# A change to a kernel

A Trainium2 kernel in raw Bass. Each change is traced through the code before it is run; then its result is given, and at the end why.

## The inputs

From the reference program:

~~~python
kernel_name = 'mk_dlrm_tower_d1_rec_r8_1a6e3d'
~~~

The reference program's inputs, by name, type and shape:

~~~text
r_dense_x: float32 [2048, 128]
ids: int32 [2048, 26]
tbl_0: float32 [1250, 128]
tbl_1: float32 [1250, 128]
tbl_2: float32 [1000, 128]
tbl_3: float32 [1000, 128]
tbl_4: float32 [1000, 128]
tbl_5: float32 [1000, 128]
tbl_6: float32 [1250, 128]
tbl_7: float32 [125000, 128]
tbl_8: float32 [12500, 128]
tbl_9: float32 [1000, 128]
tbl_10: float32 [1250, 128]
tbl_11: float32 [12500, 128]
tbl_12: float32 [1000, 128]
tbl_13: float32 [1250, 128]
tbl_14: float32 [12500, 128]
tbl_15: float32 [1250, 128]
tbl_16: float32 [12500, 128]
tbl_17: float32 [1000, 128]
tbl_18: float32 [12500, 128]
tbl_19: float32 [12500, 128]
tbl_20: float32 [12500, 128]
tbl_21: float32 [1000, 128]
tbl_22: float32 [1250, 128]
tbl_23: float32 [1250, 128]
tbl_24: float32 [1000, 128]
tbl_25: float32 [1000, 128]
W_top1: float32 [479, 512]
b_top1: float32 [512]
W_top2: float32 [512, 256]
b_top2: float32 [256]
W_top3: float32 [256, 1]
~~~

## The kernel

This version passes the check below. Parts that the changes do not touch are left out, as marked.

~~~python
import concourse.bass as bass
from concourse import mybir
from contextlib import ExitStack
import math
def diagonals(features):
    wide = features - 1
    half = wide // 2
    short = (half - 1) // 3
    split = 2 * short + 1
    first = [1, short + 1, split + 1]
    rest = [(half + 1, 0, half), (split, 0, half), (split, half, half)]
    return [[(n * wide, first[c] + n, 0, wide) for n in range(short)] + [(short * wide, *rest[c])] for c in range(3)]
def pairs(features):
    out = []
    for chunk in diagonals(features):
        for _, d, first, rows in chunk:
            for i in range(first, first + rows):
                a, b = i, i + d
                if b >= features:
                    a, b = i + 1, b - features
                out.append((min(a, b), max(a, b)))
    return out
def dlrm_tower_kernel(nc, x_t, ids_g, ids_h, gathered, held, often, w1, b1, w2, b2, w3, out):
# ... lines 24 to 27 left out
    ALU = mybir.AluOpType
    ACT = mybir.ActivationFunctionType
    UC = x_t.shape[1]
    UNITS, NH = ids_h.shape[0], ids_h.shape[1] // UC - 1
    D = gathered[0].shape[1]
    B = UNITS * UC
    NG = len(gathered)
    F = NG + 1 + NH
    DENSE = F - 1
    EXTRA = NH
    TILE = 128
    UNIT = UC // TILE
    S = 4
    SIDES = 2
    PAIR = S // SIDES
    FP = -(-F // 4) * 4
    M = PAIR * FP
    SIDE = 128 // SIDES
    FR = F + 1
    ROWS_UP = SIDE * (SIDES - 1) + M
    BANK = 512
    GB = 8
    BATCHES = UC // S // GB
    HALF = BATCHES // UNIT
    GROUPS = UC // S
    PAIRS = F * (F - 1) // 2
    ZC = 3
    ZR = PAIRS // ZC
    CHUNKS = diagonals(F)
    H1, H2 = w1.shape[1], w2.shape[1]
    N1, N2 = H1 // 128, H2 // 128
    HR = held.shape[0]
    HC = held.shape[1] // (NH * D)
    EC = often.shape[1] // D
    PC = 4
    PIECES = HC // PC
    SLOTS = NH + 1
    PER_ROW = 2
    AHEAD = 2
    DIRECT = 2
    BANKS = [(f, min(4, NG - f)) for f in range(0, NG, 4)]
    NB = len(BANKS)
    RING = 3
    GRING = 2
    HOTS = 4
    OFTEN = EXTRA_UNITS
    assert UNIT == 2 and N1 == 4 and N2 == 2 and NH % PER_ROW == 0
    assert ZC * ZR == PAIRS and HR == 128 and PC * PIECES == HC and GB * M <= BANK and FR <= FP
    assert min(OFTEN, default=2) >= 1
    def is_last(j):
        return j == UNITS - 1
    def merged(*spans):
        at = [(start + (end - start) * (n + 0.5) / len(steps), m, n, step)
              for m, (steps, start, end) in enumerate(spans) for n, step in enumerate(steps)]
        return [step for *_, step in sorted(at)]
    HELD_BACK = [("l1", n) for n in range(N1)] + [("l2", n) for n in range(N2)]
    def tables_of(i):
        return list(range(NH)) + ([EXTRA] if i in OFTEN else [])
    def pieces_of(o):
        chunks = EC if o == EXTRA else HC
        return [(c, min(PC, chunks - c)) for c in range(0, chunks, PC)]
    def bank_count(i, w):
        first, count = BANKS[w]
        return count - 1 if i in OFTEN and first + count == NG else count
    def hot_steps(o):
        return [("hot", (o, q)) for q in range(len(pieces_of(o)))]
    def steps(i):
        later, last = i > 0, is_last(i)
        rows = [("rows", w) for w in range(UNIT * NB)]
# ... lines 97 to 101 left out
        l2 = [("l2", n) for n in range(N2)] + [("weigh", 0)] if whole else []
# ... lines 103 to 105 left out
        after = {o: [] for o in tables}
# ... lines 107 to 131 left out
    def closes_bank(o):
        return o % 2 == 1 or o == EXTRA
# ... lines 134 to 137 left out
        for kind, k in plan[i]:
# ... lines 139 to 151 left out
    def pieces_by(i):
        return sum(len(pieces_of(o)) for u in range(i) for o in tables_of(u))
    def last_piece(i, o):
        return hot_nth[i, o, len(pieces_of(o)) - 1]
    ctx = ExitStack()
    with ctx:
        placed_at = {}
        def sb(name, shape, dt):
            placed_at[name] = -(-nc.sbuf_base // 32) * 32
            return ctx.enter_context(nc.sbuf_tensor(name, shape, dt))
        def sem(name):
            return ctx.enter_context(nc.semaphore(name))
        gram = sb("gram", [ROWS_UP, PAIR, F, GROUPS], fp32)
        z_h = sb("z_h", [ZR, ZC, UC], f32r)
        z_l = sb("z_l", [ZR, ZC, UC], f32r)
        h1_h = sb("h1_h", [128, N1, UC], f32r)
        h1_x = sb("h1_x", [128, 2, UC], fp32)
        h2 = nc.alloc_sbuf_tensor_at("h2", [128, N2, UC], fp32, offset=placed_at["z_h"])
        y = nc.alloc_sbuf_tensor_at("y", [1, UC], fp32, offset=placed_at["h1_x"])
        def raw_and_low(name, shape, raw_shape=None, raw_name=None):
            low = sb(name, shape, f32r)
            return nc.alloc_sbuf_tensor_at(raw_name or name[:-1] + "raw", raw_shape or shape, fp32,
                                           offset=placed_at[name]), low
        idx = sb("idx", [128, B // TILE, NG], i32)
        emb = sb("emb", [128, UNIT, NG, D], fp32)
        z_raw, h1_l = raw_and_low("h1_l", [128, N1, UC], [ZR, ZC, UC], "z_raw")
        dense = sb("dense", [128, UC], fp32)
        ident = sb("ident", [128, 128], fp32)
        row_ids = sb("row_ids", [HR, HC + EC], i32)
        ids_row = sb("ids_row", [128, SLOTS, UC], i32)
        hot = sb("hot", [HR, HOTS, PC, UC], f32r)
        late = {}
        late_at = placed_at["hot"]
        for name, shape, dt in (("z_raw", [ZR, ZC, UC], fp32), ("z_h", [ZR, ZC, UC], f32r), ("z_l", [ZR, ZC, UC], f32r),
                                ("den_h", [128, S, GROUPS], f32r), ("den_l", [128, S, GROUPS], f32r),
                                ("weigh", [128, 2, UC], fp32), ("y", [1, UC], fp32)):
            late[name] = nc.alloc_sbuf_tensor_at("late_" + name, shape, dt, offset=late_at)
            late_at += 4 * math.prod(shape[1:])
        assert late_at <= placed_at["hot"] + 4 * HOTS * PC * UC
        held_h = sb("held_h", [HR, NH, HC, D], f32r)
        held_raw, held_l = raw_and_low("held_l", [HR, NH, HC, D])
        if OFTEN:
            often_h = sb("often_h", [HR, EC, D], f32r)
            often_raw, often_l = raw_and_low("often_l", [HR, EC, D])
        feat = sb("feat", [128, UC, FP], fp32)
        den_h = sb("den_h", [128, S, GROUPS], f32r)
        den_l = sb("den_l", [128, S, GROUPS], f32r)
        w1z_h = sb("w1z_h", [ZR, ZC, H1], f32r)
        w1z_raw, w1z_l = raw_and_low("w1z_l", [ZR, ZC, H1])
        w1d_h = sb("w1d_h", [128, H1], f32r)
        w1d_raw, w1d_l = raw_and_low("w1d_l", [128, H1])
        w2_h = sb("w2_h", [128, N1, H2], f32r)
        w2_raw, w2_l = raw_and_low("w2_l", [128, N1, H2])
        w3_sb = sb("w3_sb", [128, N2], fp32)
        ones = sb("ones", [128, 1], fp32)
        b1_sb = sb("b1_sb", [128, N1], fp32)
        b2_sb = sb("b2_sb", [128, N2], fp32)
        weight_parts = [tuple(w[:, c, :] for w in (w1z_raw, w1z_h, w1z_l)) for c in range(ZC)]
        weight_parts += [tuple(w[:] for w in (w1d_raw, w1d_h, w1d_l))]
        weight_parts += [tuple(w[:, c:c + 2, :] for w in (w2_raw, w2_h, w2_l)) for c in range(0, N1, 2)]
        NW = len(weight_parts)
        products_dram = nc.dram_tensor("products_dram", [2, S, FR, F, GROUPS], fp32)
        def ps(name, shape):
            return ctx.enter_context(nc.psum_tensor(name, shape, fp32))
# ... lines 216 to 227 left out
        weights_in = sem("weights_in")
        small_in = sem("small_in")
# ... lines 230 to 248 left out
        dense_high = sem("dense_high")
        dense_low = sem("dense_low")
        z_in = [sem(f"z_in{c}") for c in range(ZC)]
        z_high = sem("z_high")
        z_low = sem("z_low")
        l1_done = sem("l1_done")
        h1_full = sem("h1_full")
        h1_high = sem("h1_high")
        h1_low = sem("h1_low")
        l2_done = sem("l2_done")
        h2_made = sem("h2_made")
        first_weighed = sem("first_weighed")
        weighed = sem("weighed")
        l3_done = sem("l3_done")
        y_made = sem("y_made")
        y_out = sem("y_out")
        block = ctx.enter_context(nc.Block())
        def reached(eng, s, value):
            if value > 0:
                eng.wait_ge(s, value)
        def copied_out(eng, i, *bank):
            eng.wait_ge(act_out, copy_nth[i, *bank] + 1)
        last_bank = {("l1", 0): (ps_feat, 0), ("l1", 1): (ps_feat, 1), ("l1", 2): (ps_feat, 2), ("l1", 3): (ps_gram, 0),
                     ("l2", 0): (ps_gram, 1), ("l2", 1): (ps_mix, 1), ("l3", 0): (ps_rows, 0)}
        mix = {("l1", 0): 0, ("l1", 1): 1, ("l1", 2): 0, ("l1", 3): 1, ("l2", 0): 0, ("l2", 1): 1, ("l3", 0): 0}
        def bank_of(j, kind, k):
            bank, slot = last_bank[kind, k] if is_last(j) else (ps_mix, mix[kind, k])
            return bank[:, slot, 0:UC]
        def products_out(eng, nth):
            reached(eng, gram_act, nth + 1)
        def products_copy(i, b):
            src = ps_gram[0:ROWS_UP, (i * BATCHES + b) % GRING, 0:GB * M].rearrange("p (g s f) -> p s f g", g=GB, f=FP)[:, :, 0:F, :]
            return gram[:, :, :, b * GB:(b + 1) * GB], src
        def slot_of(i, bank):
            return ring_nth[i, *bank] % RING
        def feature_bank(i, kind, k):
            if kind == "rows":
                h, first, n = k // NB, BANKS[k % NB][0], bank_count(i, k % NB)
                src = ps_feat[:, slot_of(i, (kind, k)), 0:n * TILE].rearrange("d (f b) -> d b f", f=n)
                return src, slice(first, first + n), slice(h * TILE, (h + 1) * TILE)
            if kind == "held" and 2 * k == EXTRA:
                return ps_feat[:, slot_of(i, (kind, k)), 0:UC].unsqueeze(2), slice(NG - 1, NG), slice(0, UC)
            if kind == "held":
                src = ps_feat[:, slot_of(i, (kind, k)), 0:2 * UC].rearrange("d (f b) -> d b f", f=2)
                return src, slice(NG + 2 * k, NG + 2 * k + 2), slice(0, UC)
            return dense[:].unsqueeze(2), slice(DENSE, DENSE + 1), slice(0, UC)
        def z_of(j):
            return (late["z_raw"], late["z_h"], late["z_l"]) if is_last(j) else (z_raw, z_h, z_l)
        def dense_of(j):
            return (late["den_h"], late["den_l"]) if is_last(j) else (den_h, den_l)
        def weigh_of(j):
            return late["weigh"] if j == UNITS - 2 else h1_x
        def y_of(j):
            return late["y"] if j == UNITS - 2 else y
        def dense_cols():
            return dense[:].rearrange("d (g s) -> d s g", s=S)
        def load_table(eng, o):
            eng.dma_start(held_raw[:, o, :, :], held[:, o * HC * D:(o + 1) * HC * D].rearrange("p (c d) -> p c d", c=HC)
                          ).then_inc(held_in[o], 16)
        def store_products(eng, i, which):
            for s in which:
                side, within = divmod(s, PAIR)
                row = side * SIDE + within * FP
                eng.dma_start(products_dram[i % 2, s, :, :, :], gram[row:row + FR, within, :, :]).then_inc(gram_stored, 16)
        def load_pairs(eng, i, which):
            for c, chunk in enumerate(CHUNKS):
                for p, d, row, rows in chunk[which]:
                    at = (i % 2) * S * FR * F * GROUPS + (row * (F + 1) + d) * GROUPS
                    eng.dma_start(z_of(i)[0][p:p + rows, c, :],
                                  bass.AP(products_dram, at, [[(F + 1) * GROUPS, rows], [FR * F * GROUPS, S], [1, GROUPS]])
                                  ).then_inc(z_in[c], 16)
        @block.sync
        def _(sp):
            def weights():
                for c in range(ZC):
                    sp.dma_start(w1z_raw[:, c, :], w1[c * ZR:(c + 1) * ZR, :]).then_inc(weights_in, 16)
                sp.dma_start(w1d_raw[:], w1[PAIRS:PAIRS + D, :]).then_inc(weights_in, 16)
                sp.dma_start(w2_raw[:], w2.rearrange("(c p) n -> p c n", p=128)).then_inc(weights_in, 16)
                sp.dma_start(w3_sb[:], w3[:, :]).then_inc(small_in, 16)
                sp.dma_start(b1_sb[:], b1[:, :]).then_inc(small_in, 16)
                sp.dma_start(b2_sb[:], b2[:, :]).then_inc(small_in, 16)
            def load_dense(i):
                reached(sp, dense_low, i)
                sp.dma_start(dense[:], x_t[i * D:(i + 1) * D, :]).then_inc(dense_in, 16)
            def load_ids_rows(i, p):
                first, end = p * PER_ROW, min((p + 1) * PER_ROW, SLOTS)
                users = [u for u in range(i) if end - 1 in tables_of(u)]
                if users:
                    sp.wait_ge(hot_made, last_piece(users[-1], end - 1) + 1)
                sp.dma_start(ids_row[:, first:end, :].rearrange("q o b -> q (o b)"),
                             ids_h[i:i + 1, first * UC:end * UC].to_broadcast([128, (end - first) * UC])
                             ).then_inc(ids_row_in[p], 16)
            def products_through_dram(i):
                sp.wait_ge(gram_act, (i + 1) * BATCHES)
                store_products(sp, i, range(S // 2) if is_last(i) else range(S))
                sp.wait_ge(gram_stored, (i + 1) * S * 16)
                if is_last(i):
                    sp.wait_ge(hot_used, len(hot_nth))
                else:
                    reached(sp, l2_done, i * N2)
                load_pairs(sp, i, slice(0, 3) if is_last(i) else slice(None))
            def store_y(j):
                sp.wait_ge(y_made, j + 1)
                sp.dma_start(out[:, j * UC:(j + 1) * UC], y_of(j)[:]).then_inc(y_out, 16)
            sp.dma_start(idx[:, 0:UNIT, :], ids_g[:, 0:UNIT, :]).then_inc(first_ids_in, 16)
            load_ids_rows(0, 0)
            sp.wait_ge(held_in[0], 16)
            for o in range(AHEAD, NH):
                if o % PER_ROW == 0:
                    load_ids_rows(0, o // PER_ROW)
                load_table(sp, o)
                if o == AHEAD:
                    sp.dma_start(idx[:, UNIT:, :], ids_g[:, UNIT:, :]).then_inc(other_ids_in, 16)
            load_dense(0)
            for i in range(UNITS):
                if i == 0:
                    weights()
                    if OFTEN:
                        sp.dma_start(often_raw[:], often.rearrange("p (c d) -> p c d", c=EC)).then_inc(often_in, 16)
                if not is_last(i):
                    for p in range(NH // PER_ROW):
                        load_ids_rows(i + 1, p)
                    if i + 1 in OFTEN:
                        load_ids_rows(i + 1, NH // PER_ROW)
                    load_dense(i + 1)
                if i > 0 and not is_last(i):
                    store_y(i - 1)
                products_through_dram(i)
            store_y(UNITS - 2)
            store_y(UNITS - 1)
            sp.wait_ge(y_out, 16 * UNITS)
        @block.gpsimd
        def _(pool):
            nc.gpsimd.iota(row_ids[:, 0:HC], pattern=[[1, HC]], base=0, channel_multiplier=HC).then_inc(numbered, 1)
            nc.gpsimd.iota(row_ids[:, HC:], pattern=[[1, EC]], base=0, channel_multiplier=EC).then_inc(numbered, 1)
            pool.wait_ge(cleared, 1)
            nc.gpsimd.affine_select(out=ident[:], in_=ident[:], compare_op=ALU.not_equal, fill=1.0, base=0,
                                    pattern=[[-1, 128]], channel_multiplier=1).then_inc(numbered, 1)
            def gather(i):
                for h in range(UNIT):
                    for w, (first, _) in enumerate(BANKS):
                        count = bank_count(i, w)
                        reached(pool, rows_full, (i - 1) * UNIT * NB + h * NB + w + 1)
                        for f in range(first, first + count):
                            table = gathered[f]
                            pool.indirect_dma_start(
                                emb[:, h, f, :], None, table,
                                bass.IndirectOffsetOnAxis(
                                    ap=idx[:, i * UNIT + h, f:f + 1].bitcast(u32), axis=0),
                            ).then_inc(rows_in[h][w], 16)
            pool.wait_ge(first_ids_in, 16)
            gather(0)
            pool.wait_ge(other_ids_in, 16)
            for i in range(1, UNITS):
                gather(i)
        @block.tensor
        def _(pe):
            def bank_free(i, bank):
                nth = ring_nth[i, *bank] - RING
                if nth >= 0:
                    copied_out(pe, *ring_bank[nth])
            def rows(i, k):
                h, w = k // NB, k % NB
                first, count = BANKS[w][0], bank_count(i, w)
                bank_free(i, ("rows", k))
                pe.wait_ge(rows_in[h][w], 16 * sum(bank_count(u, w) for u in range(i + 1)))
                for f in range(count):
                    ins = nc.tensor.transpose(ps_feat[:, slot_of(i, ("rows", k)), f * TILE:(f + 1) * TILE],
                                              emb[:, h, first + f, :], ident[:])
                ins.then_inc(rows_full, 1)
            def table(i, o):
                if o % 2 == 0:
                    bank_free(i, ("held", o // 2))
                if o == EXTRA:
                    if i == min(OFTEN):
                        pe.wait_ge(often_split, 1)
                    high, low = often_h, often_l
                else:
                    if i == 0:
                        pe.wait_ge(held_split, o + 1)
                    high, low = held_h[:, o, :, :], held_l[:, o, :, :]
                dst = ps_feat[:, slot_of(i, ("held", o // 2)), (o % 2) * UC:(o % 2 + 1) * UC]
                pieces = pieces_of(o)
                for q, (first, count) in enumerate(pieces):
                    n = hot_nth[i, o, q]
                    pe.wait_ge(hot_made, n + 1)
                    for c in range(count):
                        moving = hot[:, n % HOTS, c, :]
# ... lines 437 to 440 left out
            def products(i, b):
                if b % HALF == 0:
                    if i == 0:
                        pe.wait_ge(held_split, NH)
                    h = b // HALF
                    pe.wait_ge(act_out, max(n for (u, kind, k), n in copy_nth.items()
                                            if u == i and (kind != "rows" or k // NB <= h)) + 1)
                nth = i * BATCHES + b
                products_out(pe, nth - GRING)
                for g in range(GB):
                    for side in range(SIDES):
                        b0 = (b * GB + g) * S + side * PAIR
                        two = feat[:, b0:b0 + PAIR, :].rearrange("d s f -> d (s f)")
                        ins = nc.tensor.matmul(ps_gram[side * SIDE:side * SIDE + M, nth % GRING, g * M:(g + 1) * M],
                                               two, two, start=True, stop=True)
                ins.then_inc(gram_done, 1)
            def three(w_high, w_low, v_high, v_low):
                return [(w_high, v_high), (w_high, v_low), (w_low, v_high)]
            def l2_terms(k, c):
                n = slice(k * 128, (k + 1) * 128)
                return three(w2_h[:, c, n], w2_l[:, c, n], h1_h[:, c, :], h1_l[:, c, :])
            def l1_chunk(j, k, c):
                n = slice(k * 128, (k + 1) * 128)
                if c == 0:
                    terms = three(w1d_h[:, n], w1d_l[:, n], *(part[:, :, :] for part in dense_of(j)))
                else:
                    terms = three(w1z_h[:, c - 1, n], w1z_l[:, c - 1, n], *(part[:, c - 1, :] for part in z_of(j)[1:]))
                for m, term in enumerate(terms):
                    ins = nc.tensor.matmul(bank_of(j, "l1", k), *term, start=c == 0 and m == 0,
                                           stop=c == ZC and m == 2)
                if c == ZC:
                    ins.then_inc(l1_done, 1)
            def mix_free(j, kind, k):
                if kind == "l1" and k == 0:
                    reached(pe, y_made, j)
                elif kind == "l1" and k == 1:
                    reached(pe, h2_made, j * N2)
                elif kind == "l1":
                    pe.wait_ge(h1_high, j * N1 + k - 1)
                elif kind == "l2":
                    pe.wait_ge(h1_high, j * N1 + 3 + k)
                else:
                    pe.wait_ge(h2_made, j * N2 + 1)
            def later(j, kind, k):
                if not is_last(j):
                    mix_free(j, kind, k)
                if kind == "l1":
                    if k == 0:
                        pe.wait_ge(dense_low, j + 1)
                        pe.wait_ge(w_split, NW)
                    for c in range(ZC + 1):
                        if k == 0 and c > 0:
                            pe.wait_ge(z_low, j * ZC + c)
                        l1_chunk(j, k, c)
                elif kind == "l2":
                    for c in range(N1 - 1):
                        if k == 0:
                            pe.wait_ge(h1_low, j * N1 + c + 1)
                        for m, term in enumerate(l2_terms(k, c)):
                            nc.tensor.matmul(bank_of(j, "l2", k), *term, start=c == 0 and m == 0, stop=False)
                    if k == N2 - 1:
                        pe.wait_ge(h1_low, (j + 1) * N1)
                        for other in range(N2):
                            for m, term in enumerate(l2_terms(other, N1 - 1)):
                                ins = nc.tensor.matmul(bank_of(j, "l2", other), *term, start=False, stop=m == 2)
                            ins.then_inc(l2_done, 1)
                elif kind == "l3" and is_last(j):
                    o = bank_of(j, kind, k)
                    for c in range(N2):
                        pe.wait_ge(h2_made, j * N2 + c + 1)
                        ins = nc.tensor.matmul(o[0:1, :], w3_sb[:, c:c + 1], h2[:, c, :], start=c == 0, stop=c == N2 - 1)
                    ins.then_inc(l3_done, 1)
                elif kind == "l3":
                    pe.wait_ge(weighed, j + 1)
                    nc.tensor.matmul(bank_of(j, kind, k)[0:1, :], ones[:], weigh_of(j)[:, 1, :], start=True, stop=True
                                     ).then_inc(l3_done, 1)
            def unit(i):
                for kind, k in plan[i]:
                    if kind == "rows":
                        rows(i, k)
                    elif kind == "held":
                        table(i, k)
                    elif kind == "gram":
                        products(i, k)
                    elif kind in ("l1", "l2", "l3"):
                        later(i - 1, kind, k)
            pe.wait_ge(numbered, 3)
            pe.wait_ge(cleared, 4)
            unit(0)
            pe.wait_ge(small_in, 48)
            for i in range(1, UNITS):
                unit(i)
            j = UNITS - 1
            for kind, k in HELD_BACK:
                later(j - 1, kind, k)
            products_out(pe, (j + 1) * BATCHES - 1)
            products_out(pe, (j + 1) * BATCHES - 2)
            pe.wait_ge(dense_low, j + 1)
            for n in range(N1):
                l1_chunk(j, n, 0)
            for c in range(ZC):
                pe.wait_ge(z_low, j * ZC + c + 1)
                for n in range(N1):
                    l1_chunk(j, n, c + 1)
            later(j - 1, "l3", 0)
            pe.wait_ge(h2_made, j * N2)
            for n in range(N2):
                later(j, "l2", n)
            later(j, "l3", 0)
        @block.scalar
        def _(act):
            def table_raw(o):
                if o - 2 >= DIRECT:
                    act.wait_ge(held_split, o - 1)
                act.wait_ge(held_in[o], 16)
                nc.scalar.copy(ps_raw[o % 2], held_raw[:, o, :, :].rearrange("p c d -> p (c d)")).then_inc(raw_copied, 1)
            def table_high(o):
                act.wait_ge(held_in[o], 16)
                nc.scalar.copy(held_h[:, o, :, :], held_raw[:, o, :, :]).then_inc(held_high, 1)
            def weights_high(n):
                if n == 0:
                    act.wait_ge(weights_in, 16 * (ZC + 2))
                raw, high, _ = weight_parts[n]
                nc.scalar.copy(high, raw).then_inc(w_high, 1)
            def features(i, kind, k):
                if kind == "dense":
                    act.wait_ge(dense_in, 16 * (i + 1))
                    reached(act, gram_done, i * BATCHES)
                elif kind == "rows":
                    act.wait_ge(rows_full, i * UNIT * NB + k + 1)
                else:
                    act.wait_ge(hot_used, last_piece(i, min(2 * k + 1, EXTRA)) + 1)
                src, f, b = feature_bank(i, kind, k)
                nc.scalar.copy(feat[:, b, f], src).then_inc(act_out, 1)
            def dense_part(i):
                if is_last(i):
                    act.wait_ge(hot_used, len(hot_nth))
                else:
                    reached(act, l1_done, i * N1)
                nc.scalar.copy(dense_of(i)[0][:], dense_cols()).then_inc(dense_high, 1)
            def products(i, b):
                if b < 2:
                    reached(act, gram_stored, i * S * 16)
                act.wait_ge(gram_done, i * BATCHES + b + 1)
                nc.scalar.copy(*products_copy(i, b)).then_inc(gram_act, 1)
            def later(j, kind, k):
                if kind == "z":
                    act.wait_ge(z_in[k], 16 * len(CHUNKS[k]) * (j + 1))
                    if not is_last(j):
                        reached(act, l1_done, j * N1)
                        reached(act, weighed, j)
                    raw, high, _ = z_of(j)
                    nc.scalar.copy(high[:, k, :], raw[:, k, :]).then_inc(z_high, 1)
                elif kind == "l1":
                    act.wait_ge(h1_full, j * N1 + k + 1)
                    nc.scalar.activation(h1_h[:, k, :], bank_of(j, kind, k), ACT.Relu, bias=b1_sb[:, k:k + 1]
                                         ).then_inc(h1_high, 1)
                elif kind == "l2" and k == N2 - 1:
                    for n in range(N2):
                        act.wait_ge(l2_done, j * N2 + n + 1)
                        nc.scalar.activation(h2[:, n, :], bank_of(j, "l2", n), ACT.Relu,
                                             bias=b2_sb[:, n:n + 1]).then_inc(h2_made, 1)
            def unit(i):
                for kind, k in plan[i]:
                    if kind in ("rows", "dense"):
                        features(i, kind, k)
                    elif kind == "held" and closes_bank(k):
                        features(i, kind, k // 2)
                    elif kind == "gram":
                        products(i, k)
                    elif kind == "weights":
                        for n in range(NW):
                            weights_high(n)
                        if OFTEN:
                            act.wait_ge(often_in, 16)
                            nc.scalar.copy(often_h[:], often_raw[:]).then_inc(often_high, 1)
                    elif kind == "parts":
                        dense_part(i)
                    elif kind in ("z", "l1", "l2"):
                        later(i - 1, kind, k)
                    elif kind == "hot" and k[1] == 0 and i == 0 and k[0] + 1 < NH:
                        table_high(k[0] + 1)
                        table_raw(k[0] + 1)
            for o in range(AHEAD):
                load_table(act, o)
            act.wait_ge(cleared, 3)
            nc.scalar.copy(h1_x[:, 1, 0:1], ones[:])
            for o in range(3):
                table_high(o)
                if o >= DIRECT:
                    table_raw(o)
            unit(0)
            act.wait_ge(small_in, 48)
            for i in range(1, UNITS):
                unit(i)
            act.wait_ge(gram_act, UNITS * BATCHES)
            store_products(act, UNITS - 1, range(S // 2, S))
            for kind, k in HELD_BACK:
                if kind == "l1":
                    later(UNITS - 2, kind, k)
            act.wait_ge(gram_stored, UNITS * S * 16)
            load_pairs(act, UNITS - 1, slice(3, None))
            later(UNITS - 2, "l2", N2 - 1)
# ... lines 644 to 649 left out
        def _(dve):
            nc.vector.memset(ident[:], 0.0).then_inc(cleared, 1)
            nc.vector.memset(ones[:], 1.0).then_inc(cleared, 1)
            nc.vector.memset(ps_gram[:], 0.0).then_inc(cleared, 1)
            nc.vector.memset(feat[:, :, F:FP], 0.0).then_inc(cleared, 1)
            def table_low(o):
                dve.wait_ge(held_high, o + 1)
                if o < DIRECT:
                    nc.vector.tensor_tensor(held_l[:, o, :, :], held_raw[:, o, :, :], held_h[:, o, :, :].bitcast(fp32),
                                            ALU.subtract).then_inc(held_split, 1)
                else:
                    dve.wait_ge(raw_copied, o - DIRECT + 1)
                    nc.vector.tensor_tensor(held_l[:, o, :, :].rearrange("p c d -> p (c d)"), ps_raw[o % 2],
                                            held_h[:, o, :, :].rearrange("p c d -> p (c d)").bitcast(fp32),
                                            ALU.subtract).then_inc(held_split, 1)
            def weights_low(n):
                dve.wait_ge(w_high, n + 1)
                raw, high, low = weight_parts[n]
                nc.vector.tensor_tensor(low, raw, high.bitcast(fp32), ALU.subtract).then_inc(w_split, 1)
            def one_hot(i, o, q):
                n = hot_nth[i, o, q]
                first, count = pieces_of(o)[q]
                if q == 0:
                    p = o // PER_ROW
                    loads = sum(end in tables_of(u) for u in range(i + 1) for end in [min(p * PER_ROW + 1, EXTRA)])
                    dve.wait_ge(ids_row_in[p], 16 * loads)
                reached(dve, hot_used, n - HOTS + 1)
                number = (HC if o == EXTRA else 0) + first
                nc.vector.tensor_tensor(hot[:, n % HOTS, 0:count, :],
                                        bass.AP(ids_row, o * UC, [[SLOTS * UC, HR], [0, count], [1, UC]]),
                                        row_nums[:, number:number + count].unsqueeze(2).to_broadcast([HR, count, UC]),
                                        ALU.is_equal).then_inc(hot_made, 1)
            def dense_part(i):
                dve.wait_ge(dense_high, i + 1)
                high, low = dense_of(i)
                nc.vector.tensor_tensor(low[:], dense_cols(), high[:].bitcast(fp32), ALU.subtract
                                        ).then_inc(dense_low, 1)
            def weigh(j):
                dve.wait_ge(h2_made, (j + 1) * N2)
                to = weigh_of(j)
                nc.vector.tensor_scalar(to[:, 0, :], h2[:, 0, :], w3_sb[:, 0:1], None, ALU.mult
                                        ).then_inc(first_weighed, 1)
                dve.wait_ge(first_weighed, j + 1)
                nc.vector.scalar_tensor_tensor(to[:, 1, :], h2[:, 1, :], w3_sb[:, 1:2], to[:, 0, :],
                                               ALU.mult, ALU.add).then_inc(weighed, 1)
            def h1_lower(j, k):
                dve.wait_ge(h1_high, j * N1 + k + 1)
                dve.wait_ge(h1_full, j * N1 + k + 1)
                nc.vector.tensor_tensor(h1_l[:, k, :], h1_x[:, k % 2, :], h1_h[:, k, :].bitcast(fp32),
                                        ALU.subtract).then_inc(h1_low, 1)
            def later(j, kind, k):
                if kind == "z":
                    dve.wait_ge(z_high, j * ZC + k + 1)
                    raw, high, low = z_of(j)
                    nc.vector.tensor_tensor(low[:, k, :], raw[:, k, :], high[:, k, :].bitcast(fp32),
                                            ALU.subtract).then_inc(z_low, 1)
                elif kind == "l1":
                    dve.wait_ge(l1_done, j * N1 + k + 1)
                    if k == 0:
                        reached(dve, y_out, 16 * min(j, UNITS - 2))
                    if k >= 2:
                        dve.wait_ge(h1_low, j * N1 + k - 1)
                    nc.vector.tensor_scalar(h1_x[:, k % 2, :], bank_of(j, kind, k), b1_sb[:, k:k + 1], 0.0, ALU.add, ALU.max
                                            ).then_inc(h1_full, 1)
                    if k >= 1:
                        h1_lower(j, k - 1)
                    if k == N1 - 1:
                        h1_lower(j, k)
                elif kind == "weigh":
                    dve.wait_ge(h1_low, (j + 1) * N1)
                    weigh(j)
                elif kind == "l3":
                    dve.wait_ge(l3_done, j + 1)
                    nc.vector.tensor_copy(y_of(j)[:].rearrange("o (g s) -> o s g", s=S),
                                          bank_of(j, kind, k)[0:1, :].rearrange("o (s g) -> o s g", s=S)).then_inc(y_made, 1)
            def unit(i):
                for kind, k in plan[i]:
                    if kind == "hot":
                        if i == 0 and k[1] == 0:
                            table_low(k[0])
                        one_hot(i, *k)
                    elif kind == "next hot":
                        if not is_last(i):
                            one_hot(i + 1, *k)
                    elif kind == "weights low":
                        if OFTEN:
                            dve.wait_ge(often_high, 1)
                            nc.vector.tensor_tensor(often_l[:], often_raw[:], often_h[:].bitcast(fp32), ALU.subtract
                                                    ).then_inc(often_split, 1)
                        for n in range(NW):
                            weights_low(n)
                    elif kind == "parts":
                        dense_part(i)
                    elif kind in ("z", "l1", "weigh", "l3"):
                        later(i - 1, kind, k)
            dve.wait_ge(numbered, 2)
            nc.vector.tensor_copy(row_nums, row_ids[:]).then_inc(rows_numbered, 1)
            dve.wait_ge(rows_numbered, 1)
            for o in range(2):
                for q in range(PIECES):
                    one_hot(0, o, q)
                table_low(o)
            unit(0)
            dve.wait_ge(small_in, 48)
            for i in range(1, UNITS):
                unit(i)
            for kind, k in HELD_BACK:
                if kind == "l1":
                    later(UNITS - 2, kind, k)
            for c in range(ZC):
                later(UNITS - 1, "z", c)
            later(UNITS - 2, "weigh", 0)
            for n in range(N1):
                later(UNITS - 1, "l1", n)
            later(UNITS - 2, "l3", 0)
            later(UNITS - 1, "l3", 0)
SAMPLES = 256
HELD = 10
EXTRA_UNITS = (1, 3, 5, 7)
def kernel(**inputs):
    import numpy as _np
# ... lines 771 to 773 left out
    lay = {name: _np.asarray(a) for name, a in inputs.items()}
# ... lines 775 to 789 left out
    short = -fewest % 128
    lay["often"] = _np.pad(lay[f"tbl_{often}"], ((0, -lay[f"tbl_{often}"].shape[0] % 128), (0, 0))).reshape(128, -1)
    lay["held"] = _np.concatenate([_np.pad(lay.pop(f"tbl_{t}"), ((0, short), (0, 0))).reshape(128, -1) for t in held], 1)
    lay["ids"] = lay["ids"][:, gathered].reshape(-1, 128, len(gathered)).transpose(1, 0, 2)
    dim = lay["r_dense_x"].shape[1]
    lay["dense_t"] = lay.pop("r_dense_x").reshape(-1, SAMPLES, dim).transpose(0, 2, 1).reshape(-1, SAMPLES)
    for name in ("b_top1", "b_top2", "W_top3"):
        lay[name] = lay[name].reshape(-1, 128).T
    nc = _bacc.Bacc("TRN2", target_bir_lowering=False, num_devices=1, dynamic_dma_scratch_size=4096)
    arrays, ap = {}, {}
    for name, a in lay.items():
        a = _np.ascontiguousarray(a)
        arrays[f"in_{name}"] = a
        ap[name] = nc.dram_tensor(f"in_{name}", a.shape, _mybir.dt.from_np(a.dtype), kind="ExternalInput").ap()
    rows = lay["ids_h"].shape[0] * SAMPLES
    out = nc.dram_tensor("out_y", (1, rows), _mybir.dt.float32, kind="ExternalOutput").ap()
# ... lines 806 to 811 left out
~~~

## The check

Each version is built for the chip and then run in the instruction-level simulator with its race detector on. The run must end, and the outputs must be finite and agree with the reference within bounds. A version can fail by a data race, a semaphore race, a deadlock, NaN or inf, wrong values, a read of memory that it has not written, or a refusal by the build. The simulator fills memory that was never written with NaN and refuses most reads of bytes that still belong to an earlier tile.

## Change 1, to the kernel above

~~~diff
--- before.py
+++ after.py
@@ -162,8 +162,8 @@
         def sem(name):
             return ctx.enter_context(nc.semaphore(name))
         gram = sb("gram", [ROWS_UP, PAIR, F, GROUPS], fp32)
-        z_h = sb("z_h", [ZR, ZC, UC], f32r)
-        z_l = sb("z_l", [ZR, ZC, UC], f32r)
+        z_h = sb("z_h", [ZR + 1, ZC, UC], f32r)
+        z_l = sb("z_l", [ZR + 1, ZC, UC], f32r)
         h1_h = sb("h1_h", [128, N1, UC], f32r)
         h1_x = sb("h1_x", [128, 2, UC], fp32)
         h2 = nc.alloc_sbuf_tensor_at("h2", [128, N2, UC], fp32, offset=placed_at["z_h"])
@@ -182,7 +182,7 @@
         hot = sb("hot", [HR, HOTS, PC, UC], f32r)
         late = {}
         late_at = placed_at["hot"]
-        for name, shape, dt in (("z_raw", [ZR, ZC, UC], fp32), ("z_h", [ZR, ZC, UC], f32r), ("z_l", [ZR, ZC, UC], f32r),
+        for name, shape, dt in (("z_raw", [ZR, ZC, UC], fp32), ("z_h", [ZR + 1, ZC, UC], f32r), ("z_l", [ZR + 1, ZC, UC], f32r),
                                 ("den_h", [128, S, GROUPS], f32r), ("den_l", [128, S, GROUPS], f32r),
                                 ("weigh", [128, 2, UC], fp32), ("y", [1, UC], fp32)):
             late[name] = nc.alloc_sbuf_tensor_at("late_" + name, shape, dt, offset=late_at)
@@ -196,17 +196,17 @@
         feat = sb("feat", [128, UC, FP], fp32)
         den_h = sb("den_h", [128, S, GROUPS], f32r)
         den_l = sb("den_l", [128, S, GROUPS], f32r)
-        w1z_h = sb("w1z_h", [ZR, ZC, H1], f32r)
-        w1z_raw, w1z_l = raw_and_low("w1z_l", [ZR, ZC, H1])
+        w1z_h = sb("w1z_h", [ZR + 1, ZC, H1], f32r)
+        w1z_raw, w1z_l = raw_and_low("w1z_l", [ZR + 1, ZC, H1])
         w1d_h = sb("w1d_h", [128, H1], f32r)
         w1d_raw, w1d_l = raw_and_low("w1d_l", [128, H1])
         w2_h = sb("w2_h", [128, N1, H2], f32r)
         w2_raw, w2_l = raw_and_low("w2_l", [128, N1, H2])
         w3_sb = sb("w3_sb", [128, N2], fp32)
         ones = sb("ones", [128, 1], fp32)
-        b1_sb = sb("b1_sb", [128, N1], fp32)
         b2_sb = sb("b2_sb", [128, N2], fp32)
-        weight_parts = [tuple(w[:, c, :] for w in (w1z_raw, w1z_h, w1z_l)) for c in range(ZC)]
+        z_rows = [ZR + (c == ZC - 1) for c in range(ZC)]
+        weight_parts = [tuple(w[0:z_rows[c], c, :] for w in (w1z_raw, w1z_h, w1z_l)) for c in range(ZC)]
         weight_parts += [tuple(w[:] for w in (w1d_raw, w1d_h, w1d_l))]
         weight_parts += [tuple(w[:, c:c + 2, :] for w in (w2_raw, w2_h, w2_l)) for c in range(0, N1, 2)]
         NW = len(weight_parts)
@@ -252,11 +252,12 @@
         z_high = sem("z_high")
         z_low = sem("z_low")
         l1_done = sem("l1_done")
-        h1_full = sem("h1_full")
+        bias_row = sem("bias_row")
         h1_high = sem("h1_high")
         h1_low = sem("h1_low")
         l2_done = sem("l2_done")
         h2_made = sem("h2_made")
+        h2_last = sem("h2_last")
         first_weighed = sem("first_weighed")
         weighed = sem("weighed")
         l3_done = sem("l3_done")
@@ -321,11 +322,11 @@
         def _(sp):
             def weights():
                 for c in range(ZC):
-                    sp.dma_start(w1z_raw[:, c, :], w1[c * ZR:(c + 1) * ZR, :]).then_inc(weights_in, 16)
+                    sp.dma_start(w1z_raw[0:ZR, c, :], w1[c * ZR:(c + 1) * ZR, :]).then_inc(weights_in, 16)
+                sp.dma_start(w1z_raw[ZR:ZR + 1, ZC - 1, :], b1[:, :]).then_inc(weights_in, 16)
                 sp.dma_start(w1d_raw[:], w1[PAIRS:PAIRS + D, :]).then_inc(weights_in, 16)
                 sp.dma_start(w2_raw[:], w2.rearrange("(c p) n -> p c n", p=128)).then_inc(weights_in, 16)
                 sp.dma_start(w3_sb[:], w3[:, :]).then_inc(small_in, 16)
-                sp.dma_start(b1_sb[:], b1[:, :]).then_inc(small_in, 16)
                 sp.dma_start(b2_sb[:], b2[:, :]).then_inc(small_in, 16)
             def load_dense(i):
                 reached(sp, dense_low, i)
@@ -464,7 +465,9 @@
                 if c == 0:
                     terms = three(w1d_h[:, n], w1d_l[:, n], *(part[:, :, :] for part in dense_of(j)))
                 else:
-                    terms = three(w1z_h[:, c - 1, n], w1z_l[:, c - 1, n], *(part[:, c - 1, :] for part in z_of(j)[1:]))
+                    rows = slice(0, z_rows[c - 1])
+                    terms = three(w1z_h[rows, c - 1, n], w1z_l[rows, c - 1, n],
+                                  *(part[rows, c - 1, :] for part in z_of(j)[1:]))
                 for m, term in enumerate(terms):
                     ins = nc.tensor.matmul(bank_of(j, "l1", k), *term, start=c == 0 and m == 0,
                                            stop=c == ZC and m == 2)
@@ -476,9 +479,9 @@
                 elif kind == "l1" and k == 1:
                     reached(pe, h2_made, j * N2)
                 elif kind == "l1":
-                    pe.wait_ge(h1_high, j * N1 + k - 1)
+                    pe.wait_ge(h1_low, j * N1 + k - 1)
                 elif kind == "l2":
-                    pe.wait_ge(h1_high, j * N1 + 3 + k)
+                    pe.wait_ge(h1_low, j * N1 + 3 + k)
                 else:
                     pe.wait_ge(h2_made, j * N2 + 1)
             def later(j, kind, k):
@@ -488,6 +491,7 @@
                     if k == 0:
                         pe.wait_ge(dense_low, j + 1)
                         pe.wait_ge(w_split, NW)
+                        pe.wait_ge(bias_row, 2)
                     for c in range(ZC + 1):
                         if k == 0 and c > 0:
                             pe.wait_ge(z_low, j * ZC + c)
@@ -507,7 +511,10 @@
                 elif kind == "l3" and is_last(j):
                     o = bank_of(j, kind, k)
                     for c in range(N2):
-                        pe.wait_ge(h2_made, j * N2 + c + 1)
+                        if c == 0:
+                            pe.wait_ge(h2_made, j * N2 + 1)
+                        else:
+                            pe.wait_ge(h2_last, 1)
                         ins = nc.tensor.matmul(o[0:1, :], w3_sb[:, c:c + 1], h2[:, c, :], start=c == 0, stop=c == N2 - 1)
                     ins.then_inc(l3_done, 1)
                 elif kind == "l3":
@@ -527,7 +534,7 @@
             pe.wait_ge(numbered, 3)
             pe.wait_ge(cleared, 4)
             unit(0)
-            pe.wait_ge(small_in, 48)
+            pe.wait_ge(small_in, 32)
             for i in range(1, UNITS):
                 unit(i)
             j = UNITS - 1
@@ -559,7 +566,7 @@
                 nc.scalar.copy(held_h[:, o, :, :], held_raw[:, o, :, :]).then_inc(held_high, 1)
             def weights_high(n):
                 if n == 0:
-                    act.wait_ge(weights_in, 16 * (ZC + 2))
+                    act.wait_ge(weights_in, 16 * (ZC + 3))
                 raw, high, _ = weight_parts[n]
                 nc.scalar.copy(high, raw).then_inc(w_high, 1)
             def features(i, kind, k):
@@ -572,12 +579,17 @@
                     act.wait_ge(hot_used, last_piece(i, min(2 * k + 1, EXTRA)) + 1)
                 src, f, b = feature_bank(i, kind, k)
                 nc.scalar.copy(feat[:, b, f], src).then_inc(act_out, 1)
+            def bias_ones(j):
+                nc.scalar.copy(z_of(j)[1][96:ZR + 1, ZC - 1, :], ones[96:ZR + 1, :].to_broadcast([ZR + 1 - 96, UC])
+                               ).then_inc(bias_row, 1)
             def dense_part(i):
                 if is_last(i):
                     act.wait_ge(hot_used, len(hot_nth))
                 else:
                     reached(act, l1_done, i * N1)
                 nc.scalar.copy(dense_of(i)[0][:], dense_cols()).then_inc(dense_high, 1)
+                if is_last(i):
+                    bias_ones(i)
             def products(i, b):
                 if b < 2:
                     reached(act, gram_stored, i * S * 16)
@@ -590,13 +602,12 @@
                         reached(act, l1_done, j * N1)
                         reached(act, weighed, j)
                     raw, high, _ = z_of(j)
-                    nc.scalar.copy(high[:, k, :], raw[:, k, :]).then_inc(z_high, 1)
+                    nc.scalar.copy(high[0:ZR, k, :], raw[:, k, :]).then_inc(z_high, 1)
                 elif kind == "l1":
-                    act.wait_ge(h1_full, j * N1 + k + 1)
-                    nc.scalar.activation(h1_h[:, k, :], bank_of(j, kind, k), ACT.Relu, bias=b1_sb[:, k:k + 1]
-                                         ).then_inc(h1_high, 1)
+                    act.wait_ge(l1_done, j * N1 + k + 1)
+                    nc.scalar.activation(h1_h[:, k, :], bank_of(j, kind, k), ACT.Relu).then_inc(h1_high, 1)
                 elif kind == "l2" and k == N2 - 1:
-                    for n in range(N2):
+                    for n in range(1 if is_last(j) else N2):
                         act.wait_ge(l2_done, j * N2 + n + 1)
                         nc.scalar.activation(h2[:, n, :], bank_of(j, "l2", n), ACT.Relu,
                                              bias=b2_sb[:, n:n + 1]).then_inc(h2_made, 1)
@@ -625,12 +636,13 @@
                 load_table(act, o)
             act.wait_ge(cleared, 3)
             nc.scalar.copy(h1_x[:, 1, 0:1], ones[:])
+            bias_ones(0)
             for o in range(3):
                 table_high(o)
                 if o >= DIRECT:
                     table_raw(o)
             unit(0)
-            act.wait_ge(small_in, 48)
+            act.wait_ge(small_in, 32)
             for i in range(1, UNITS):
                 unit(i)
             act.wait_ge(gram_act, UNITS * BATCHES)
@@ -681,45 +693,46 @@
                                         ALU.is_equal).then_inc(hot_made, 1)
             def dense_part(i):
                 dve.wait_ge(dense_high, i + 1)
+                if i == 0 or is_last(i):
+                    bias_zeros(i)
                 high, low = dense_of(i)
                 nc.vector.tensor_tensor(low[:], dense_cols(), high[:].bitcast(fp32), ALU.subtract
                                         ).then_inc(dense_low, 1)
+            def bias_zeros(j):
+                dve.wait_ge(bias_row, 3 if is_last(j) else 1)
+                nc.vector.tensor_tensor(z_of(j)[2][96:ZR + 1, ZC - 1, :], ones[96:ZR + 1, :].to_broadcast([ZR + 1 - 96, UC]),
+                                        z_of(j)[1][96:ZR + 1, ZC - 1, :].bitcast(fp32), ALU.subtract).then_inc(bias_row, 1)
             def weigh(j):
                 dve.wait_ge(h2_made, (j + 1) * N2)
                 to = weigh_of(j)
+                if j < UNITS - 2:
+                    reached(dve, y_out, 16 * j)
                 nc.vector.tensor_scalar(to[:, 0, :], h2[:, 0, :], w3_sb[:, 0:1], None, ALU.mult
                                         ).then_inc(first_weighed, 1)
                 dve.wait_ge(first_weighed, j + 1)
                 nc.vector.scalar_tensor_tensor(to[:, 1, :], h2[:, 1, :], w3_sb[:, 1:2], to[:, 0, :],
                                                ALU.mult, ALU.add).then_inc(weighed, 1)
-            def h1_lower(j, k):
-                dve.wait_ge(h1_high, j * N1 + k + 1)
-                dve.wait_ge(h1_full, j * N1 + k + 1)
-                nc.vector.tensor_tensor(h1_l[:, k, :], h1_x[:, k % 2, :], h1_h[:, k, :].bitcast(fp32),
-                                        ALU.subtract).then_inc(h1_low, 1)
             def later(j, kind, k):
                 if kind == "z":
                     dve.wait_ge(z_high, j * ZC + k + 1)
                     raw, high, low = z_of(j)
-                    nc.vector.tensor_tensor(low[:, k, :], raw[:, k, :], high[:, k, :].bitcast(fp32),
+                    nc.vector.tensor_tensor(low[0:ZR, k, :], raw[:, k, :], high[0:ZR, k, :].bitcast(fp32),
                                             ALU.subtract).then_inc(z_low, 1)
                 elif kind == "l1":
-                    dve.wait_ge(l1_done, j * N1 + k + 1)
-                    if k == 0:
-                        reached(dve, y_out, 16 * min(j, UNITS - 2))
-                    if k >= 2:
-                        dve.wait_ge(h1_low, j * N1 + k - 1)
-                    nc.vector.tensor_scalar(h1_x[:, k % 2, :], bank_of(j, kind, k), b1_sb[:, k:k + 1], 0.0, ALU.add, ALU.max
-                                            ).then_inc(h1_full, 1)
-                    if k >= 1:
-                        h1_lower(j, k - 1)
-                    if k == N1 - 1:
-                        h1_lower(j, k)
+                    dve.wait_ge(h1_high, j * N1 + k + 1)
+                    nc.vector.scalar_tensor_tensor(h1_l[:, k, :], bank_of(j, kind, k), 0.0, h1_h[:, k, :].bitcast(fp32),
+                                                   ALU.max, ALU.subtract).then_inc(h1_low, 1)
+                elif kind == "l2":
+                    dve.wait_ge(l2_done, j * N2 + k + 1)
+                    nc.vector.tensor_scalar(h2[:, k, :], bank_of(j, kind, k), b2_sb[:, k:k + 1], 0.0, ALU.add, ALU.max
+                                            ).then_inc(h2_last, 1)
                 elif kind == "weigh":
                     dve.wait_ge(h1_low, (j + 1) * N1)
                     weigh(j)
                 elif kind == "l3":
                     dve.wait_ge(l3_done, j + 1)
+                    if j == UNITS - 2:
+                        dve.wait_ge(y_out, 16 * (UNITS - 2))
                     nc.vector.tensor_copy(y_of(j)[:].rearrange("o (g s) -> o s g", s=S),
                                           bank_of(j, kind, k)[0:1, :].rearrange("o (s g) -> o s g", s=S)).then_inc(y_made, 1)
             def unit(i):
@@ -750,7 +763,7 @@
                     one_hot(0, o, q)
                 table_low(o)
             unit(0)
-            dve.wait_ge(small_in, 48)
+            dve.wait_ge(small_in, 32)
             for i in range(1, UNITS):
                 unit(i)
             for kind, k in HELD_BACK:
@@ -761,6 +774,7 @@
             later(UNITS - 2, "weigh", 0)
             for n in range(N1):
                 later(UNITS - 1, "l1", n)
+            later(UNITS - 1, "l2", N2 - 1)
             later(UNITS - 2, "l3", 0)
             later(UNITS - 1, "l3", 0)
 SAMPLES = 256
@@ -793,8 +807,9 @@
     lay["ids"] = lay["ids"][:, gathered].reshape(-1, 128, len(gathered)).transpose(1, 0, 2)
     dim = lay["r_dense_x"].shape[1]
     lay["dense_t"] = lay.pop("r_dense_x").reshape(-1, SAMPLES, dim).transpose(0, 2, 1).reshape(-1, SAMPLES)
-    for name in ("b_top1", "b_top2", "W_top3"):
+    for name in ("b_top2", "W_top3"):
         lay[name] = lay[name].reshape(-1, 128).T
+    lay["b_top1"] = lay["b_top1"].reshape(1, -1)
     nc = _bacc.Bacc("TRN2", target_bir_lowering=False, num_devices=1, dynamic_dma_scratch_size=4096)
     arrays, ap = {}, {}
     for name, a in lay.items():
~~~

### Trace

1. Hunks in order.
 - `z_h`, `z_l`, late `z_h`/`z_l`, `w1z_h` and `w1z_l`/`w1z_raw` get ZR+1 rows.
 - `b1_sb` goes; `z_rows` sets the row count per chunk.
 - Semaphores: `h1_full` goes, `bias_row` and `h2_last` come.
 - Weight loads: b1 goes to row ZR of chunk ZC-1. `weights_in` target is 16*(ZC+3), `small_in` target 32.
 - `l1_chunk` slices rows. `mix_free` waits on `h1_low`. PE waits for `bias_row` 2, and l3 of the last unit for `h2_last`.
 - ACT: `bias_ones`, z copy on 0:ZR, l1 without bias or `h1_full`, last l2 only n=0.
 - DVE: `bias_zeros`, fused h1 low, last l2 k=1, `y_out` waits moved.
 - Host: b_top1 becomes (1, -1).

2. Sizes. `D` is 128 from the layout. F must give a ZR for which `96:ZR + 1` is sensible. With F = 27, wide = 26, half = 13, short = 4, so a chunk has 4*26+13 = 117 rows; 3*117 = 351 = 27*26/2. ZR+1 = 118, below 128. Slice 96:118 is 22 partitions starting at a quadrant. The late region is 3*3072+2*1024+2048+1024 = 14336 bytes, inside hot's 16384, unchanged per partition. SBUF does not grow, because only rows were added.

3. Does `h2` destroy the ones row? `h2` lies on `z_h` with N2*UC*4 = 2048 bytes. Chunk 2 of `z_h` occupies bytes 2048..3071. The row is in chunk ZC-1 = 2, so `h2` never reaches it. The z copy now writes `high[0:ZR]`, which leaves row 117 alone in every unit. `z_l` has no alias, and its low write also stops at ZR.

4. Who writes weight row 117? The b1 DMA writes `w1z_raw[117:118, 2, :]`, 512 values. DMAs in `weights_in`: 3+1+1+1 = 6, target 16*6. `small_in` holds w3 and b2: 32, matching three waits. `weight_parts[2]` covers 0:118, chunks 0 and 1 cover 0:117, and `l1_chunk` uses the same `z_rows`. Row 117 of chunks 0 and 1 is unwritten but also unread. The product gives w_h*1 + w_h*0 + w_l*1 = b1 to split precision. `rows` inside `l1_chunk` is local, so the function `rows` survives.

5. `bias_ones(0)`: ACT has waited for `cleared` 3, so `ones` is set. It increments `bias_row` to 1. `bias_zeros(0)` waits for 1, computes ones - z_h = 0 into `z_l[96:118, 2]`, and makes 2. Both inputs and output start at partition 96, one quadrant, so the Trainium skill's mixed-quadrant hang (page on VectorE) does not apply.

6. Can ACT's z copy of unit 0 overwrite `z_h[96:117, 2]` while `bias_zeros(0)` reads it? ACT waits for `z_in`. SP issues `load_pairs(0)` after `load_dense(1)`, which does `reached(sp, dense_low, 1)`. DVE raises `dense_low` after `bias_zeros` in its FIFO. The read is therefore ordered before the copy.

7. Same question for the last unit. ACT's `bias_ones` follows `hot_used` at its total, so hot is dead; `bias_zeros` waits for 3. ACT's z copy of the last unit: printed code puts `later(UNITS - 2, "l2", ...)` before the lines left out, where that copy must be. It waits `l2_done`, which needs `h1_low` of UNITS-2, issued by DVE in HELD_BACK after its whole unit plan, parts included. PE reads the last ones row after `dense_low` j+1, which follows `bias_zeros`.

8. Semaphore race on `bias_row`? Increments are ACT 1, DVE 2, ACT 3, DVE 4. DVE 2 follows a wait for 1. ACT 3 follows all `hot_used`, which needs hots made by DVE after unit 0. DVE 4 follows a wait for 3. The chain is total, so value 2 always means the first two.

9. PSUM banks in l1. ACT reads bank k after `l1_done`, then DVE reads it after `h1_high`: no simultaneous read. PE on mix: k=2 waits `h1_low` j*4+1 (k=0 read), k=3 waits j*4+2, l2 0 waits j*4+3 (bank 0 last held k=2), l2 1 waits j*4+4. The last reader is now DVE, and the waits follow it. All of these refer to earlier plan items, so no cycle; plan lines partly left out, but l2 already waited on the same `h1_low` values. The new DVE instruction has one PSUM input and one SBUF input, legal; it computes max(x,0) - h1_h, which is the residue.

10. `h1_l` lies on `z_raw`. DVE writes it after `h1_high`, itself after `l1_done`, after `z_low` of all chunks, so both readers of `z_raw` are finished. The next load waits `l2_done`. ACT's `h1_h` write for j+1 follows `l1_done`, issued after PE's l2 of j, which needed all `h1_low` of j.

11. y and `h1_x` share partition 0. `h1_x` is now written by `weigh(j)` only. `weigh(j)` waits `y_out` 16*j: for j=1, 16, from `store_y(0)` which SP issues at i=1 before its product wait. For j=UNITS-2 the late buffers serve. The last y goes to `y`, last read by the store of UNITS-3; l3 of UNITS-2 waits 16*(UNITS-2), and SP has issued exactly that many. PE's read of `weigh_of(j)[:, 1]` ends before DVE passes `l3_done`, ahead of the next weigh. ACT's start-up write of `h1_x[:, 1, 0:1]` precedes `h2_made` on its queue.

12. Last l2. ACT does n=0 from `ps_gram` slot 1; DVE does n=1 from `ps_mix` slot 1, different banks. `h2[:, 1]` was read by `weigh(UNITS-2)`; PE's l3 of that unit waited `weighed` before l2 of the last. PE waits `h2_made` j*2+1 and `h2_last` 1, and nobody wants j*2+2. DVE performs it before both l3 steps, and PE's l2 of the last unit needs no `y_made`, so no deadlock.

13. Left-out ACT lines may still name something removed; the printed lines give no sign. Relu without bias uses a default of zero, whose handling is the builder's. The riskiest new access is DVE's read of `z_h[96:118, 2]` against ACT's z copy, closed by `reached(sp, dense_low, i)`. The forecast is a pass.

Verdict before the run: it passes the check (chance of passing: 86 in 100).

### Result

The version passed the check.

## Why change 1 passed

A near version failed with a semaphore race:

~~~text
SemaphoreRace: DVE (I-6279) waits for semaphore $166 y_out >= 96, which can be met by SP (I-326) (incremented it to 96) and also by SP (I-364) (incremented it to 112): on hardware the wait may pass after either.
~~~

From that version to this one:

~~~diff
--- before.py
+++ after.py
@@ -732,5 +732,5 @@
                 elif kind == "l3":
                     dve.wait_ge(l3_done, j + 1)
-                    if is_last(j):
+                    if j == UNITS - 2:
                         dve.wait_ge(y_out, 16 * (UNITS - 2))
                     nc.vector.tensor_copy(y_of(j)[:].rearrange("o (g s) -> o s g", s=S),
~~~

The likeliest place to break was the reuse of `y`. The old `reached(dve, y_out, 16 * min(j, UNITS - 2))` in the l1 branch is removed, and the last unit's l3 overwrites `y`, which the store of unit UNITS-3 may still be reading. The message's 96 equals `16 * (UNITS - 2)`, so UNITS is 8: six stores make 96, and `store_y(6)` makes 112.

`store_y(6)` waits for `y_made` 7, which DVE increments at the end of l3 of unit 6. The near version waited for 96 under `if is_last(j)`, in l3 of unit 7, after that increment. SP could then already have raised `y_out` to 112, and no wait orders that increment after the one to 96, so either increment could meet the wait; this is the message's pair I-326 and I-364.

Here `if j == UNITS - 2:` puts the wait before `y_made` 7, so 112 cannot exist yet. DVE's order still carries the protection to the later write of `y`. Unit 6 writes `late["y"]`, so waiting there is early but sufficient.

The waits in `weigh` obey the same rule: at `16 * j`, `store_y(j)` still needs the `y_made` of l3 of j, which follows on DVE. The rule comes from the message; the order comes from the code.

On a chip. No chip run of this version is shown, and a pass in the simulator leaves that open.

The trace in hindsight. The forecast was right. Step 11 decided it: it placed the wait at l3 of UNITS-2 and found that SP "has issued exactly that many". It did not spell out that `store_y(UNITS - 2)` is held by `y_made`, which is what excludes 112.

A phrase in step 11 is false: "`h1_x` is now written by `weigh(j)` only". ACT's start-up copy also writes `h1_x[:, 1, 0:1]`, as the step itself says later, and l3 writes `h1_x[0:1, 0, :]` through `y`, which lies at the offset of `h1_x`.

Step 2 assumed F = 27, which the printed lines do not state; its D = 128 follows from the load of `x_t[i * D:(i + 1) * D, :]` into the 128 rows of `dense`. Steps 7, 9 and 13 touch left-out lines. The pass settles, for the simulator, the left-out ACT lines and the Relu without a bias.

To carry over. When a wait on a DMA completion semaphore is moved, check that at its new place the next increment is still blocked by something the waiting engine has yet to do, or is ordered after the increments that the wait counts, as well as that the target count is enough to protect the buffer.
